# A change to a kernel

A Trainium2 kernel in raw Bass. Each change is traced through the code before it is run; then its result is given, and at the end why.

## The inputs

From the reference program:

~~~python
kernel_name = 'mk_xattn_ffn_d2_seqx_r4_8a31a8'
~~~

The reference program's inputs, by name, type and shape:

~~~text
x: float32 [16, 256, 256]
ctx_768: float32 [16, 256, 192]
mask_BxS_bk0: bool [16, 256]
L0_xattn_q_w: float32 [256, 256]
L0_xattn_q_b: float32 [256]
L0_xattn_kv_w: float32 [192, 512]
L0_xattn_kv_b: float32 [512]
L0_xattn_proj_w: float32 [256, 256]
L0_xattn_proj_b: float32 [256]
L0_ffn_w_gate: float32 [704, 256]
L0_ffn_w_up: float32 [704, 256]
L0_ffn_w_down: float32 [256, 704]
L1_xattn_Wq: float32 [256, 256]
L1_xattn_Wkv: float32 [512, 192]
L1_ffn_ternary_weight: int32 [256, 256]
L1_ffn_bias: float32 [256]
L1_ffn_act_scale: float32 []
~~~

## The kernel

This version passes the check below. Parts that the changes do not touch are left out, as marked.

~~~python
from contextlib import ExitStack
import concourse.bass as bass
from concourse import mybir
F32 = mybir.dt.float32
F16 = mybir.dt.float16
I32 = mybir.dt.int32
U8 = mybir.dt.uint8
ALU = mybir.AluOpType
ACT = mybir.ActivationFunctionType
AX_X = mybir.AxisListType.X
P = 128
B, N, C = 16, 256, 256
CC = 192
H, D = 16, 16
I = 704
BLK = 16
T = N // P
KC = C // P
CK = CC // 2
IC = 6
IP = IC * P
GC = I // 2
HB = 32
ROWS = 4 * D
MROW = 96
MSC = 64.0
SCALE = float(D) ** -0.5
EPS = 1e-5
WS = 64.0
HS = 16.0
# ... lines 31 to 39 stand in the diff
    amax, scale, inv, t1, sh, scaled, sh16, sl16 = [c[:, 0:n] for c in sc]
    wide = lambda a: a.rearrange("p (b k) -> p b k", k=BLK)
    rep = lambda a: a.unsqueeze(2).to_broadcast([P, n, BLK])
    vec = nc.vector
    s_amax = step(vec.tensor_reduce(amax, wide(src), AX_X, ALU.max, apply_absolute_value=True))
    need(s_amax)
    s_scale = step(vec.tensor_scalar(scale, amax, 1.0 / 6.0, 1e-12, ALU.mult, ALU.max))
    need(s_scale)
    s_inv = step(vec.reciprocal(inv, scale))
    s_scaled = step(vec.tensor_scalar(scaled, scale, gain, None, ALU.mult))
    need(s_inv)
    s_xn = step(vec.tensor_tensor(wide(f0), wide(src), rep(inv), ALU.mult))
    need(s_scaled)
    s_t1 = step(vec.scalar_tensor_tensor(t1, scaled, 2.0 ** 15 + 1, scaled, ALU.mult, ALU.subtract))
# ... lines 54 to 70 left out
def two_layers(nc, x, ctx_768, mask, q_w, q_b, kv_w, kv_b, proj_w, proj_b, w_gate, w_up, w_down,
# ... lines 72 to 75 left out
    with ExitStack() as ctx:
        sems = {}
        def sem(name):
            if name not in sems:
                sems[name] = ctx.enter_context(nc.semaphore(name))
            return sems[name]
        def sb(name, shape, dt=F32, stack=ctx):
            return stack.enter_context(nc.sbuf_tensor(name, shape, dt))
        banks = ctx.enter_context(nc.psum_tensor("banks", [P, 8, 512], F32))
        bank = lambda n: banks[:, n, :]
        ident = sb("ident", [P, P])
        ident16 = sb("ident16", [P, P], F16)
        w_q0 = sb("w_q0", [P, 2, KC, C], F16)
        w_q1 = sb("w_q1", [P, 2, KC, C], F16)
        w_pj = sb("w_pj", [P, 2, KC, C], F16)
        w_kv0 = sb("w_kv0", [CK + 1, 2, 2, 2 * C], F16)
        w_kv1 = sb("w_kv1", [CK, 2, 2, 2 * C], F16)
        w_gu = sb("w_gu", [P, 2, KC, 2 * I], F16)
        w_dn = sb("w_dn", [P, 2, IC, C], F16)
        w_t = sb("w_t", [P, KC, C], F16)
        qb = sb("qb", [P, 2])
        pb = sb("pb", [P, C])
        b1 = sb("b1", [P, C])
# ... lines 99 to 104 stand in the diff
        v1_next = sb("v1_next", [P, T, C])
        xb = sb("xb", [P, T, C])
        x1 = sb("x1", [P, T, C])
        x2 = sb("x2", [P, T, C])
        oT = sb("oT", [P, 4, N])
# ... lines 110 to 113 left out
        PER = {"x_loaded": 16, "c_loaded": 16, "m_loaded": 16, "scores_ready": 32, "max_taken": 32,
               "sT_filled": 32, "probs_ready": 32, "pv_done": 8, "o_bank_read": 4,
               "hq_ready": 2, "hid_ready": 4, "o0_rsum": 2, "o1_rsum": 2, "x3_ready": 2, "out_stored": 16, "dve_chain": 40}
        for n in range(SHARED):
            PER[f"misc_filled{n}"] = PER[f"misc_read{n}"] = len(MISC) // SHARED
        for l in (0, 1):
            PER[f"q_stored{l}"] = PER[f"k_stored{l}"] = 16
            PER[f"q_stack{l}"] = PER[f"k_stack{l}"] = 64
            PER[f"m_stack{l}"] = 32
        for s in "PFQL":
            PER[f"{s}_stats"] = PER[f"{s}_mv"] = PER[f"{s}_y"] = 2
# ... lines 125 to 131 stand in the diff
            nat_pj = sb("nat_pj", [P, KC, C], F32, own)
            nat_q1 = sb("nat_q1", [P, KC, C], F32, own)
            nat_kv0 = sb("nat_kv0", [CK + 1, 2, 2 * C], F32, own)
            nat_kv1 = sb("nat_kv1", [P, 4, CC], F32, own)
            nat_gu = [sb(f"nat_gu{n}", [P, IC, C], F32, own) for n in (0, 1)]
# ... lines 137 to 139 left out
            g0 = sb("setup_f0", [P, IC * C], F32, own)
            g1 = sb("setup_f1", [P, IC * C], F32, own)
            g16 = sb("setup_r", [P, IC * C], F16, own)
            parts = sb("setup_parts", [P, 2, IC * C], F16, own)
# ... lines 144 to 147 left out
            def _(sp):
# ... lines 149 to 151 left out
                for name, dst, src in (
                    ("gu0", nat_gu[0][:, 0:IC - 1, :], w_gate[0:whole, :].rearrange("(c p) n -> p c n", p=P)),
                    ("gu0", nat_gu[0][0:I - whole, IC - 1, :], w_gate[whole:I, :]),
                    ("gu1", nat_gu[1][:, 0:IC - 1, :], w_up[0:whole, :].rearrange("(c p) n -> p c n", p=P)),
                    ("gu1", nat_gu[1][0:I - whole, IC - 1, :], w_up[whole:I, :]),
# ... lines 157 to 160 left out
                    ("kv0", nat_kv0[0:CK, :, :], kv_w.rearrange("(c p) n -> p c n", p=CK)),
                    ("kv0", nat_kv0[CK:CK + 1, 0, :], kv_b.unsqueeze(0)),
# ... lines 163 to 165 left out
                    ("vec", b1[:, :], bias1.partition_broadcast(P)),
                    ("vec", asc[:, :], act_scale.partition_broadcast(P)),
                ):
# ... lines 169 to 174 stand in the diff
                             ).then_inc(sem("k_dram_zeroed"), 16)
                sp.wait_ge(sem("k_dram_zeroed"), 16)
                sp.wait_ge(sem("nat_vec"), 64)
            @block.gpsimd
            def _(pool):
                nc.gpsimd.memset(nat_gu[0][:, IC - 1, :], 0.0).then_inc(sem("nat_zeroed"), 1)
                nc.gpsimd.memset(nat_gu[1][:, IC - 1, :], 0.0).then_inc(sem("nat_zeroed"), 1)
# ... lines 182 to 210 left out
            def _(dve):
# ... lines 212 to 220 left out
                def split(w, nat):
                    link(nc.vector.tensor_copy(w[:, 0, :, :], nat))
                    nc.vector.tensor_tensor(w[:, 1, :, :], nat, w[:, 0, :, :], ALU.subtract)
# ... lines 224 to 244 left out
                for n in range(3):
# ... lines 246 to 248 left out
                    fp4_quantize(nc, step, need, src, IC * C // BLK, qsc, g0[:, :], g1[:, :], g16[:, :],
                                 parts[:, 0, :], parts[:, 1, :], WS).then_inc(sem("parts_ready"), 1)
# ... lines 251 to 262 left out
            def _(pe):
                pe.wait_ge(sem("ident_ready"), 2)
                pe.wait_ge(sem("nat_q1"), 16)
                for c in range(KC):
                    for o in range(KC):
                        last = nc.tensor.transpose(bank(0)[:, c * C + o * P:c * C + (o + 1) * P],
                                                   nat_q1[:, o, c * P:(c + 1) * P], ident[:, :])
                last.then_inc(sem("tr32_ready"), 1)
                pe.wait_ge(sem("nat_kv1"), 16)
                for c in range(2):
                    for o in range(4):
                        last = nc.tensor.transpose(banks[0:CK, 1 + c, o * P:(o + 1) * P],
                                                   nat_kv1[:, o, c * CK:(c + 1) * CK], ident[:, :])
                    last.then_inc(sem("tr32_ready"), 1)
                pe.wait_ge(sem("nat_tf_ready"), 1)
                for c in range(KC):
                    for o in range(KC):
                        last = nc.tensor.transpose(bank(3)[:, c * C + o * P:c * C + (o + 1) * P],
                                                   nat_tf[:, o, c * P:(c + 1) * P], ident[:, :])
                last.then_inc(sem("tr32_ready"), 1)
                for n in range(3):
                    pe.wait_ge(sem("parts_ready"), n + 1)
                    for p in range(2):
                        for k in range(2):
                            t16 = bank(4 + (n * 4 + p * 2 + k) % 4).bitcast(F16)
                            for c in range(IC):
                                at = (c * KC + k) * P if n < 2 else (k * IC + c) * P
# ... lines 290 to 297 stand in the diff
        p_yT = sb("p_yT", [P, 2, KC, N], F16)
        q_parts = [sb(f"q_parts{l}", [P, 2, 2, N], F16) for l in (0, 1)]
        k_parts = [sb(f"k_parts{l}", [P, 2, 2, N], F16) for l in (0, 1)]
        negmax = [sb(f"negmax{l}", [P, T, H]) for l in (0, 1)]
        m_parts = [sb(f"m_parts{l}", [P, T, 2, H], F16) for l in (0, 1)]
        m_T = [sb(f"m_T{l}", [2 * H, N], F16) for l in (0, 1)]
        probs = sb("probs", [P, 8, T * N])
        rsum = sb("rsum", [P, T, H])
        o_n = sb("o_n", [P, T, C])
        o_nT = sb("o_nT", [P, 2, KC, N], F16)
        f_y = sb("f_y", [P, T, C])
# ... lines 309 to 315 stand in the diff
        hqT = sb("hqT", [P, 2, IC, N], F16)
        q_y = sb("q_y", [P, T, C])
        q_yT = sb("q_yT", [P, 2, KC, N], F16)
# ... lines 319 to 322 left out
        l_xT = sb("l_xT", [P, KC, N], F16)
# ... lines 324 to 330 left out
        def ready(eng, name, i, k=None):
            per = PER[name]
            eng.wait_ge(sem(name), i * per + (per if k is None else k))
            if eng is nc.sync:
                settle(eng)
        def before(eng, name, i):
            eng.wait_ge(sem(name), i * PER[name])
            if eng is nc.sync:
                settle(eng)
        def settle(eng):
            eng.sem_inc(sem("settled"), 1)
        def bank_of(name):
            return 5 + MISC.index(name) % SHARED
# ... lines 344 to 346 left out
        def filled(ins, name):
            ins.then_inc(sem(f"misc_filled{MISC.index(name) % SHARED}"), 1)
        def wait_filled(eng, name, i):
            at = MISC.index(name)
            ready(eng, f"misc_filled{at % SHARED}", i, at // SHARED + 1)
        def read(ins, name):
            ins.then_inc(sem(f"misc_read{MISC.index(name) % SHARED}"), 1)
        def wait_read(eng, name, i):
            at = MISC.index(name)
            ready(eng, f"misc_read{at % SHARED}", i, at // SHARED + 1)
        O_BANK = 4
        block = ctx.enter_context(nc.Block())
        @block.sync
        def _(sp):
            def store_parts(which, l):
                parts, dram = (q_parts, q_dram) if which == "q" else (k_parts, k_dram)
                sp.dma_start(dram[l].rearrange("c (m h) d t -> (h d) c m t", m=2),
                             parts[l][:, :, :, :]).then_inc(sem(f"{which}_stored{l}"), 16)
            def fill_stack(which, l):
                dram, dst = (q_dram, 0) if which == "q" else (k_dram, 1)
                for s in range(4):
                    c = s // 2 if which == "q" else s % 2
                    sp.dma_start(stacks[l][dst][s * D:(s + 1) * D, :, :],
                                 dram[l][c].rearrange("h d t -> d h t")).then_inc(sem(f"{which}_stack{l}"), 16)
            def load_max(l):
                for c in range(2):
# ... lines 373 to 385 stand in the diff
                before(sp, "m_f_ready", i)
                before(sp, "Q_rstd_m", i)
                with nc.allow_non_contiguous_dma(reason="256 bytes"):
                    sp.dma_start(m_in[:, :], mask[((i + B - 3) & (B - 1)), :].rearrange("(t p) -> p t", p=P)
                                 ).then_inc(sem("m_loaded"), 16)
                ready(sp, "k_stack1", i)
                ready(sp, "k_part_lo1", i)
                store_parts("k", 1)
                ready(sp, "k_part_lo0", i)
                before(sp, "k_stack0", i)
                store_parts("k", 0)
                ready(sp, "k_stored0", i)
                ready(sp, "pv_done", i, 4)
                fill_stack("k", 0)
                ready(sp, "q_part_lo0", i)
                before(sp, "q_stack0", i)
                store_parts("q", 0)
                ready(sp, "q_stored0", i)
                fill_stack("q", 0)
# ... lines 405 to 419 stand in the diff
                sp.wait_ge(sem(f"q_stored{l}"), 16 * (PASSES + 1))
        @block.tensor
        def _(pe):
            def transpose32(name, src, rows, i):
                wait_free(pe, name, i)
                for c in range(2):
                    for t in range(T):
                        last = nc.tensor.transpose(
                            banks[0:rows, bank_of(name), c * N + t * P:c * N + (t + 1) * P],
                            src[:, t, c * rows:(c + 1) * rows], ident[:, :])
                filled(last, name)
            def transpose16(name, srcs, rows, i):
                wait_free(pe, name, i)
                t16 = bank(bank_of(name)).bitcast(F16)
                for n, s in enumerate(srcs):
                    last = nc.tensor.transpose(t16[0:rows, n * P:(n + 1) * P], s, ident16[:, :])
                filled(last, name)
            def product(dst, a, b, chunks):
                terms = [(p_a, p_b, c) for c in chunks for p_a, p_b in ((0, 0), (1, 0), (0, 1))]
                for n, (p_a, p_b, c) in enumerate(terms):
                    last = nc.tensor.matmul(dst, a(p_a, c), b(p_b, c), start=(n == 0), stop=(n == len(terms) - 1))
                return last
            def features(name, w, xT, rows, i):
                wait_free(pe, name, i)
                for m in range(2):
                    last = product(bank(bank_of(name))[:, m * N:(m + 1) * N],
                                   lambda p, c: w[0:rows[c], p, c, m * P:(m + 1) * P],
                                   lambda p, c: xT[0:rows[c], p, c, :], range(2))
                filled(last, name)
            def tokens(name, xT, w, rows, at, i):
                wait_free(pe, name, i)
                for t in range(T):
                    last = product(bank(bank_of(name))[:, t * C:(t + 1) * C],
                                   lambda p, c: xT[0:rows[c], p, c, t * P:(t + 1) * P],
                                   lambda p, c: w[0:rows[c], p, c, at:at + C], range(len(rows)))
# ... lines 455 to 465 stand in the diff
            def scores_t(l, g, i):
                for h in range(4 * g, 4 * g + 4):
                    ready(pe, "probs_ready", i, l * H + h - 1)
                    for c in range(T):
                        last = nc.tensor.matmul(bank(2 + h % 2)[:, c * N:(c + 1) * N],
                                                stacks[l][1][0:MROW + 2, h, c * P:(c + 1) * P],
                                                stacks[l][0][0:MROW + 2, h, :], start=True, stop=True)
                    last.then_inc(sem("sT_filled"), 1)
            def values(l, g, i):
                ready(pe, "probs_ready", i, l * H + 4 * g + 4)
                if g % 2 == 0:
                    ready(pe, "o_bank_read", i, 2 * l + g // 2)
                for c in range(T):
                    for j in range(4):
                        h = 4 * g + j
                        last = nc.tensor.matmul(bank(O_BANK)[j * HB:(j + 1) * HB, (g % 2) * N:(g % 2 + 1) * N],
                                                v_aug[l][:, c, h, :], probs[:, h % 8, c * N:(c + 1) * N],
                                                start=(c == 0), stop=(c == T - 1), skip_group_check=True)
                last.then_inc(sem("pv_done"), 1)
            def o_rows(name, t, i):
                wait_free(pe, name, i)
                for g in range(4):
                    last = nc.tensor.transpose(bank(bank_of(name))[:, g * P:(g + 1) * P],
                                               oT[:, g, t * P:(t + 1) * P], ident[:, :])
                filled(last, name)
            def hidden_t(t, i):
                for p in range(2):
                    transpose16(f"HT{t}" + "hl"[p], [hq[:, t, p, c * P:(c + 1) * P] for c in range(IC)], P, i)
            def gate_up(t, c, i):
                for name, off in ((f"G{t}{c}", 0), (f"U{t}{c}", I)):
                    wait_free(pe, name, i)
                    last = product(bank(bank_of(name))[:, 0:GC],
                                   lambda p, k: f_qT[:, p, k, t * P:(t + 1) * P],
                                   lambda p, k: w_gu[:, p, k, off + c * GC:off + (c + 1) * GC], range(KC))
                    filled(last, name)
            def max_t(name, l, i):
                ready(pe, f"m_parts_ready{l}", i)
# ... lines 503 to 534 stand in the diff
                wait_free(pe, "LF", i)
                for t in range(T):
                    for c in range(KC):
                        last = nc.tensor.matmul(bank(bank_of("LF"))[:, t * C:(t + 1) * C],
# ... lines 539 to 591 stand in the diff
            def exp(l, g, i):
                for h in range(4 * g, 4 * g + 4):
                    at = l * H + h
                    ready(act, "sT_filled", i, at + 1)
                    if h % 4 == 0:
                        ready(act, "pv_done", i, l * 4 + g - 1)
                    nc.scalar.activation(probs[:, h % 8, :], bank(2 + h % 2), ACT.Exp, scale=SCALE
                                         ).then_inc(sem("probs_ready"), 1)
            def copy_o(l, half, i):
                wait_filled(act, "OT1" if l else "RO1", i)
                ready(act, "pv_done", i, 4 * l + 2 * half + 2)
                nc.scalar.activation(oT[:, 2 * half:2 * half + 2, :],
                                     bank(O_BANK).rearrange("p (g n) -> p g n", g=2), ACT.Copy
                                     ).then_inc(sem("o_bank_read"), 1)
            def halves(name, rows=P):
                return banks[0:rows, bank_of(name), :].rearrange("p (c n) -> p c n", c=2)
            def hi_and_full(name, hi, rows, i):
                wait_filled(act, name, i)
                nc.scalar.activation(hi, halves(name, rows), ACT.Copy)
                read(nc.scalar.activation(full[name][0:rows, :, :], halves(name, rows), ACT.Copy), name)
            def copy16(name, dst, src, i):
                wait_filled(act, name, i)
                read(nc.scalar.activation(dst, src(bank(bank_of(name)).bitcast(F16)), ACT.Copy), name)
            def hidden_T(t, i):
                for p in range(2):
                    copy16(f"HT{t}" + "hl"[p], hqT[:, p, :, t * P:(t + 1) * P],
                           lambda b: b[:, 0:IP].rearrange("p (c n) -> p c n", c=IC), i)
            def silu_of(t, c, i):
                ready(act, "hid_ready", i, 2 * t + c - 1)
                wait_filled(act, f"G{t}{c}", i)
# ... lines 622 to 646 stand in the diff
                    for m in range(2):
# ... lines 648 to 674 stand in the diff
                copy_o(1, 1, i)
        @block.gpsimd
        def _(pool):
            def norm(s, dst, i, factor=None):
                x_ = {"P": x_in, "F": x1, "Q": x2, "L": x3}[s]
                ready(pool, f"{s}_mv", i)
                settle(pool)
                nc.gpsimd.tensor_scalar(var_eps[s][:, :], mean_var[s][:, :, 1], EPS, None, ALU.add
                                        ).then_inc(sem(f"{s}_ve"), 1)
                nc.gpsimd.tensor_scalar(neg_mean[s][:, :], mean_var[s][:, :, 0], -1.0, None, ALU.mult
# ... lines 685 to 697 left out
                for t in range(T):
                    nc.gpsimd.tensor_scalar(dst[:, t, :], x_[:, t, :], neg_mean[s][:, t:t + 1], r[:, t:t + 1],
                                            ALU.add, ALU.mult).then_inc(sem(f"{s}_y"), 1)
            def lo_of(name, lo, hi, rows, ready_name, i):
                wait_read(pool, name, i)
                nc.gpsimd.tensor_tensor(lo, full[name][0:rows, :, :], hi, ALU.subtract
                                        ).then_inc(sem(ready_name), 1)
            with pool.Fori(1, PASSES + 1) as i:
                before(pool, "pv_done", i)
                settle(pool)
                nc.gpsimd.tensor_copy(v_aug[1][:, :, :, 0:D],
# ... lines 709 to 737 stand in the diff
            def statistics(s, src, i):
                for t in range(T):
                    nc.vector.bn_stats(stats[s][:, t, :], src[:, t, :]).then_inc(sem(f"{s}_stats"), 1)
                for t in range(T):
                    ready(dve, f"{s}_stats", i, t + 1)
                    settle(dve)
# ... lines 744 to 765 stand in the diff
                nc.vector.reciprocal(rsum[:, t, :], o[:, :, D]).then_inc(sem(f"o{l}_rsum"), 1)
                ready(dve, f"o{l}_rsum", i, t + 1)
                read(nc.vector.tensor_tensor(o_n[:, t, :].rearrange("p (h d) -> p h d", h=H), o[:, :, 0:D],
                                             rsum[:, t, :].unsqueeze(2).to_broadcast([P, H, D]), ALU.mult), name)
            def hidden(t, c, i):
                wait_read(dve, f"G{t}{c}", i)
                wait_filled(dve, f"U{t}{c}", i)
                ins = nc.vector.scalar_tensor_tensor(hid[:, t, c * GC:(c + 1) * GC],
                                                     bank(bank_of(f"U{t}{c}"))[:, 0:GC], 1.0 / WS,
                                                     silu[:, c, :], ALU.mult, ALU.mult)
                read(ins, f"U{t}{c}")
                wait_read(dve, f"U{t}{c}", i)
                dve.sem_inc(sem("hid_ready"), 1)
            with dve.Fori(1, PASSES + 1) as i:
# ... lines 780 to 785 left out
                def quantize_hidden(t):
                    fp4_quantize(nc, step, need, hid[:, t, :], I // BLK, qsc, f0[:, :], f1[:, :], r16[:, :],
# ... lines 788 to 847 stand in the diff
        "L1_xattn_Wkv", "L1_ffn_ternary_weight", "L1_ffn_bias", "L1_ffn_act_scale"]
def kernel(**inputs):
# ... lines 850 to 867 left out
~~~

## The check

Each version is built for the chip and then run in the instruction-level simulator with its race detector on. The run must end, and the outputs must be finite and agree with the reference within bounds. A version can fail by a data race, a semaphore race, a deadlock, NaN or inf, wrong values, a read of memory that it has not written, or a refusal by the build. The simulator fills memory that was never written with NaN and refuses most reads of bytes that still belong to an earlier tile.

## Change 1, to the kernel above

~~~diff
--- before.py
+++ after.py
@@ -31,9 +31,10 @@
 LAG = 3
 PASSES = B + LAG
 MAGIC = 1.5 * 2.0 ** 23
-MISC = """RO0 RO1 K1 V1 CT PX PK PV PQ HT0h HT0l XI LF OT0 OT1 OX HT1h HT1l DN PJ QX Q1 PM FT
-          G00 U00 G01 U01 QM G10 U10 G11 U11""".split()
+MISC = """K1 V1 CT PX RO0 RO1 PK PQ HT0h HT0l PV OT0 OT1 HT1h HT1l OX DN XI LF PJ QX Q1 FT
+          G00 U00 G01 U01 G10 U10 G11 U11 QM PM""".split()
 SHARED = 3
+MAXIMA = [(0, n) for n in range(8)] + [(1, n) for n in range(16)] + [(0, n) for n in range(8, 16)]
 assert len(MISC) % SHARED == 0
 def fp4_quantize(nc, step, need, src, blocks, sc, f0, f1, r16, hi, lo, gain):
     n = blocks
@@ -99,6 +100,8 @@
         asc = sb("asc", [P, 1])
         asc_inv = sb("asc_inv", [P, 1])
         minus_half = sb("minus_half", [P, T])
+        x_in = sb("x_in", [P, T, C])
+        c_in = sb("c_in", [P, T, CC])
         ctxT = sb("ctxT", [CK + 1, 2, 2, N], F16)
         stacks = [[sb(f"{a}_stack{l}", [P, H, N], F16) for a in "qk"] for l in (0, 1)]
         v_aug = [sb(f"v_aug{l}", [P, T, H, HB]) for l in (0, 1)]
@@ -125,7 +128,7 @@
             PER[f"{s}_nm"] = PER[f"{s}_ve"] = PER[f"{s}_rstd"] = 1
         once = ("ctxT_lo k_part_lo1 p_yT_lo k_part_lo0 q_part_lo0 o_nT_lo f_q_ready l_x_ready m_f_ready "
                 "m_part_hi0 m_part_hi1 m_parts_ready0 m_parts_ready1 v_aug1_ready x3b_ready xb_ready "
-                "Q_rstd_m L_rstd_m q_yT_hi q_part_hi1")
+                "Q_rstd_m L_rstd_m q_yT_lo q_part_lo1")
         PER.update((name, 1) for name in once.split())
         with ExitStack() as own:
             nat_q0 = sb("nat_q0", [P, KC, C], F32, own)
@@ -169,6 +172,10 @@
                     sp.dma_start(dst, src).then_inc(sem("nat_" + name), 16)
                 with nc.allow_non_contiguous_dma(reason="256 biases, once"):
                     sp.dma_start(qb[:, :], q_b.rearrange("(c p) -> p c", p=P)).then_inc(sem("nat_vec"), 16)
+                sp.dma_start(x_in[:, :, :], x[0, :, :].rearrange("(t p) c -> p t c", p=P)
+                             ).then_inc(sem("x_loaded"), 16)
+                sp.dma_start(c_in[:, :, :], ctx_768[0, :, :].rearrange("(t p) c -> p t c", p=P)
+                             ).then_inc(sem("c_loaded"), 16)
                 sp.wait_ge(sem("zeros_ready"), 1)
                 sp.dma_start(k_dram[1].rearrange("c h d t -> (c h d t)").rearrange("(p n) -> p n", p=P),
                              stacks[1][0][:, 0:4, :].rearrange("p h n -> p (h n)")
@@ -290,8 +297,6 @@
                                 last = nc.tensor.transpose(t16[:, c * P:(c + 1) * P],
                                                            parts[:, p, at:at + P], ident16[:, :])
                             last.then_inc(sem("tr16_ready"), 1)
-        x_in = sb("x_in", [P, T, C])
-        c_in = sb("c_in", [P, T, CC])
         m_in = sb("m_in", [P, T], U8)
         m_f = sb("m_f", [P, T])
         p_y = sb("p_y", [P, T, C])
@@ -309,7 +314,7 @@
         f_q = sb("f_q", [P, 2, T, C], F16)
         f_qT = sb("f_qT", [P, 2, KC, N], F16)
         silu = sb("silu", [P, 2, GC])
-        full = {n: sb(f"full_{n}", [P, 2, N]) for n in ("K1", "CT", "PX", "PK", "PQ", "OX")}
+        full = {n: sb(f"full_{n}", [P, 2, N]) for n in ("K1", "CT", "PX", "PK", "PQ", "OX", "QX", "Q1")}
         f0 = sb("f0", [P, I])
         f1 = sb("f1", [P, I])
         r16 = sb("r16", [P, I], F16)
@@ -373,13 +378,6 @@
                     sp.dma_start(stacks[l][0][MROW + c:MROW + c + 1, :, :],
                                  m_T[l][c * H:(c + 1) * H, :]).then_inc(sem(f"m_stack{l}"), 16)
             with sp.Fori(1, PASSES + 1) as i:
-                before(sp, "xb_ready", i)
-                before(sp, "P_y", i)
-                sp.dma_start(x_in[:, :, :], x[((i + B - 1) & (B - 1)), :, :].rearrange("(t p) c -> p t c", p=P)
-                             ).then_inc(sem("x_loaded"), 16)
-                before(sp, "ctxT_lo", i)
-                sp.dma_start(c_in[:, :, :], ctx_768[((i + B - 1) & (B - 1)), :, :].rearrange("(t p) c -> p t c", p=P)
-                             ).then_inc(sem("c_loaded"), 16)
                 before(sp, "pv_done", i)
                 before(sp, "k_stored1", i)
                 fill_stack("k", 1)
@@ -405,15 +403,23 @@
                 wait_read(sp, "LF", i)
                 sp.dma_start(out[((i + B - 4) & (B - 1)), :, :].rearrange("(t p) c -> p t c", p=P),
                              res[:, :, :]).then_inc(sem("out_stored"), 16)
-                wait_read(sp, "Q1", i)
+                ready(sp, "q_part_lo1", i)
                 before(sp, "q_stack1", i)
                 store_parts("q", 1)
+                ready(sp, "q_stored1", i)
+                fill_stack("q", 1)
+                ready(sp, "xb_ready", i)
+                sp.dma_start(x_in[:, :, :], x[(i & (B - 1)), :, :].rearrange("(t p) c -> p t c", p=P)
+                             ).then_inc(sem("x_loaded"), 16)
+                sp.dma_start(c_in[:, :, :], ctx_768[(i & (B - 1)), :, :].rearrange("(t p) c -> p t c", p=P)
+                             ).then_inc(sem("c_loaded"), 16)
+                wait_read(sp, "QM", i)
+                load_max(1)
                 wait_read(sp, "PM", i)
                 load_max(0)
-                ready(sp, "q_stored1", i)
-                fill_stack("q", 1)
-                wait_read(sp, "QM", i)
-                load_max(1)
+            sp.wait_ge(sem("x_loaded"), 16 * (PASSES + 2))
+            sp.wait_ge(sem("c_loaded"), 16 * (PASSES + 2))
+            sp.wait_ge(sem("m_stack0"), PER["m_stack0"] * (PASSES + 1))
             sp.wait_ge(sem("out_stored"), 16 * (PASSES + 1))
             for l in (0, 1):
                 sp.wait_ge(sem(f"k_stored{l}"), 16 * (PASSES + 1))
@@ -455,11 +461,11 @@
                 filled(last, name)
             def scores(l, n, i):
                 t, pair = n % T, n // T
-                at = l * 16 + n
+                at = MAXIMA.index((l, n))
                 ready(pe, "max_taken", i, at - 1)
                 for k in range(2):
                     h = 2 * pair + k
-                    last = nc.tensor.matmul(bank(n % 2)[:, k * N:(k + 1) * N],
+                    last = nc.tensor.matmul(bank(at % 2)[:, k * N:(k + 1) * N],
                                             stacks[l][0][0:MROW, h, t * P:(t + 1) * P],
                                             stacks[l][1][0:MROW, h, :], start=True, stop=True)
                 last.then_inc(sem("scores_ready"), 1)
@@ -503,32 +509,40 @@
                 transpose16(name, [m_parts[l][:, t, :, :].rearrange("p c h -> p (c h)") for t in range(T)],
                             2 * H, i)
             with pe.Fori(1, PASSES + 1) as i:
+                features("K1", w_kv1, ctxT, (CK, CK), i)
+                tokens("V1", ctxT, w_kv1, (CK, CK), C, i)
                 before(pe, "m_stack0", i)
                 scores_t(0, 0, i)
-                before(pe, "o_bank_read", i)
-                o_rows("RO0", 0, i)
-                o_rows("RO1", 1, i)
-                before(pe, "ctxT_lo", i)
-                features("K1", w_kv1, ctxT, (CK, CK), i)
-                scores_t(0, 1, i)
-                values(0, 0, i)
-                tokens("V1", ctxT, w_kv1, (CK, CK), C, i)
                 ready(pe, "c_loaded", i)
                 transpose32("CT", c_in, CK, i)
                 ready(pe, "P_y", i)
                 transpose32("PX", p_y, P, i)
+                before(pe, "o_bank_read", i)
+                o_rows("RO0", 0, i)
+                o_rows("RO1", 1, i)
+                scores_t(0, 1, i)
+                values(0, 0, i)
+                ready(pe, "ctxT_lo", i)
+                features("PK", w_kv0, ctxT, (CK + 1, CK), i)
                 scores_t(0, 2, i)
                 values(0, 1, i)
-                ready(pe, "ctxT_lo", i)
-                features("PK", w_kv0, ctxT, (CK + 1, CK), i)
-                tokens("PV", ctxT, w_kv0, (CK + 1, CK), C, i)
+                ready(pe, "p_yT_lo", i)
+                features("PQ", w_q0, p_yT, (P, P), i)
                 scores_t(0, 3, i)
                 values(0, 2, i)
-                ready(pe, "p_yT_lo", i)
-                features("PQ", w_q0, p_yT, (P, P), i)
-                values(0, 3, i)
                 ready(pe, "hq_ready", i, 1)
                 hidden_t(0, i)
+                values(0, 3, i)
+                tokens("PV", ctxT, w_kv0, (CK + 1, CK), C, i)
+                ready(pe, "o_bank_read", i, 2)
+                o_rows("OT0", 0, i)
+                o_rows("OT1", 1, i)
+                ready(pe, "hq_ready", i, 2)
+                hidden_t(1, i)
+                wait_read(pe, "OT1", i)
+                transpose32("OX", o_n, P, i)
+                wait_read(pe, "HT1l", i)
+                tokens("DN", hqT, w_dn, (P,) * IC, 0, i)
                 ready(pe, "l_x_ready", i)
                 transpose16("XI", [l_x[:, t, c * P:(c + 1) * P] for c in range(KC) for t in range(T)], P, i)
                 wait_read(pe, "XI", i)
@@ -539,53 +553,44 @@
                                                 l_xT[:, c, t * P:(t + 1) * P],
                                                 w_t[:, c, :], start=(c == 0), stop=(c == KC - 1))
                 filled(last, "LF")
-                ready(pe, "o_bank_read", i, 2)
-                o_rows("OT0", 0, i)
-                o_rows("OT1", 1, i)
-                wait_read(pe, "OT1", i)
-                transpose32("OX", o_n, P, i)
-                ready(pe, "hq_ready", i, 2)
-                hidden_t(1, i)
+                ready(pe, "o_nT_lo", i)
+                tokens("PJ", o_nT, w_pj, (P, P), 0, i)
                 ready(pe, "k_stack0", i)
                 ready(pe, "q_stack0", i)
                 for n in range(4):
                     scores(0, n, i)
-                wait_read(pe, "HT1l", i)
-                tokens("DN", hqT, w_dn, (P,) * IC, 0, i)
+                ready(pe, "Q_y", i)
+                transpose32("QX", q_y, P, i)
                 for n in range(4, 8):
                     scores(0, n, i)
-                ready(pe, "o_nT_lo", i)
-                tokens("PJ", o_nT, w_pj, (P, P), 0, i)
-                for n in range(8, 12):
-                    scores(0, n, i)
-                ready(pe, "Q_y", i)
-                transpose32("QX", q_y, P, i)
-                for n in range(12, 16):
-                    scores(0, n, i)
-                wait_read(pe, "QX", i)
+                ready(pe, "q_yT_lo", i)
                 features("Q1", w_q1, q_yT, (P, P), i)
-                max_t("PM", 0, i)
                 ready(pe, "f_q_ready", i)
                 transpose16("FT", [f_q[:, p, t, c * P:(c + 1) * P] for p in range(2) for c in range(KC)
                                    for t in range(T)], P, i)
                 wait_read(pe, "FT", i)
-                gate_up(0, 0, i)
                 ready(pe, "k_stack1", i)
-                ready(pe, "q_stack1", i)
-                for n in range(8):
-                    scores(1, n, i)
-                gate_up(0, 1, i)
-                for n in range(8, 16):
-                    scores(1, n, i)
+                for k in range(4):
+                    gate_up(k // 2, k % 2, i)
+                    if k == 0:
+                        ready(pe, "q_stack1", i)
+                    for n in range(4 * k, 4 * k + 4):
+                        scores(1, n, i)
+                for n in range(8, 12):
+                    scores(0, n, i)
                 max_t("QM", 1, i)
-                gate_up(1, 0, i)
-                gate_up(1, 1, i)
+                for n in range(12, 16):
+                    scores(0, n, i)
                 ready(pe, "m_stack1", i)
                 ready(pe, "v_aug1_ready", i)
                 scores_t(1, 0, i)
-                for g in range(1, 4):
-                    scores_t(1, g, i)
-                    values(1, g - 1, i)
+                scores_t(1, 1, i)
+                values(1, 0, i)
+                max_t("PM", 0, i)
+                scores_t(1, 2, i)
+                values(1, 1, i)
+                scores_t(1, 3, i)
+                values(1, 2, i)
                 values(1, 3, i)
         @block.scalar
         def _(act):
@@ -622,25 +627,19 @@
                 read(nc.scalar.activation(silu[:, c, :], bank(bank_of(f"G{t}{c}"))[:, 0:GC], ACT.Silu,
                                           scale=1.0 / WS), f"G{t}{c}")
             with act.Fori(1, PASSES + 1) as i:
-                exp(0, 0, i)
                 before(act, "k_stored1", i)
                 hi_and_full("K1", k_parts[1][:, 0, :, :], P, i)
-                exp(0, 1, i)
                 wait_filled(act, "V1", i)
                 ready(act, "v_aug1_ready", i)
                 read(nc.scalar.activation(v1_next[:, :, :], halves("V1"), ACT.Copy), "V1")
+                exp(0, 0, i)
                 hi_and_full("CT", ctxT[0:CK, 0, :, :], CK, i)
                 hi_and_full("PX", p_yT[:, 0, :, :], P, i)
+                exp(0, 1, i)
+                before(act, "k_stored0", i)
+                hi_and_full("PK", k_parts[0][:, 0, :, :], P, i)
                 exp(0, 2, i)
                 copy_o(0, 0, i)
-                before(act, "k_stored0", i)
-                hi_and_full("PK", k_parts[0][:, 0, :, :], P, i)
-                exp(0, 3, i)
-                ready(act, "pv_done", i, 4)
-                wait_filled(act, "PV", i)
-                read(nc.scalar.activation(v_aug[0][:, :, :, 0:D],
-                                          bank(bank_of("PV")).rearrange("p (t h d) -> p t h d", t=T, h=H),
-                                          ACT.Copy), "PV")
                 before(act, "q_stored0", i)
                 wait_filled(act, "PQ", i)
                 for dst in (q_parts[0][:, 0, :, :], full["PQ"]):
@@ -648,27 +647,28 @@
                         ins = nc.scalar.activation(dst[:, m, :], bank(bank_of("PQ"))[:, m * N:(m + 1) * N],
                                                    ACT.Identity, bias=qb[:, m:m + 1])
                 read(ins, "PQ")
+                exp(0, 3, i)
                 hidden_T(0, i)
                 copy_o(0, 1, i)
+                wait_filled(act, "PV", i)
+                read(nc.scalar.activation(v_aug[0][:, :, :, 0:D],
+                                          bank(bank_of("PV")).rearrange("p (t h d) -> p t h d", t=T, h=H),
+                                          ACT.Copy), "PV")
+                hidden_T(1, i)
+                hi_and_full("OX", o_nT[:, 0, :, :], P, i)
                 copy16("XI", l_xT[:, :, :].rearrange("p c n -> p (c n)"), lambda b: b[:, 0:KC * N], i)
-                hi_and_full("OX", o_nT[:, 0, :, :], P, i)
-                hidden_T(1, i)
-                wait_filled(act, "QX", i)
-                nc.scalar.activation(q_yT[:, 0, :, :], halves("QX"), ACT.Copy).then_inc(sem("q_yT_hi"), 1)
+                hi_and_full("QX", q_yT[:, 0, :, :], P, i)
                 before(act, "q_stored1", i)
-                wait_filled(act, "Q1", i)
-                nc.scalar.activation(q_parts[1][:, 0, :, :], halves("Q1"), ACT.Copy).then_inc(sem("q_part_hi1"), 1)
+                hi_and_full("Q1", q_parts[1][:, 0, :, :], P, i)
+                copy16("FT", f_qT[:, :, :, :].rearrange("p a c n -> p (a c n)"), lambda b: b, i)
+                for k in range(4):
+                    silu_of(k // 2, k % 2, i)
+                before(act, "m_stack1", i)
+                copy16("QM", m_T[1][:, :], lambda b: b[0:2 * H, 0:N], i)
+                exp(1, 0, i)
+                exp(1, 1, i)
                 before(act, "m_stack0", i)
                 copy16("PM", m_T[0][:, :], lambda b: b[0:2 * H, 0:N], i)
-                copy16("FT", f_qT[:, :, :, :].rearrange("p a c n -> p (a c n)"), lambda b: b, i)
-                silu_of(0, 0, i)
-                silu_of(0, 1, i)
-                before(act, "m_stack1", i)
-                copy16("QM", m_T[1][:, :], lambda b: b[0:2 * H, 0:N], i)
-                silu_of(1, 0, i)
-                silu_of(1, 1, i)
-                exp(1, 0, i)
-                exp(1, 1, i)
                 exp(1, 2, i)
                 copy_o(1, 0, i)
                 exp(1, 3, i)
@@ -709,29 +709,31 @@
                                       v1_next[:, :, :].rearrange("p t (h d) -> p t h d", h=H)
                                       ).then_inc(sem("v_aug1_ready"), 1)
                 norm("P", p_y, i)
+                lo_of("K1", k_parts[1][:, 1, :, :], k_parts[1][:, 0, :, :], P, "k_part_lo1", i)
+                lo_of("CT", ctxT[0:CK, 1, :, :], ctxT[0:CK, 0, :, :], CK, "ctxT_lo", i)
+                lo_of("PX", p_yT[:, 1, :, :], p_yT[:, 0, :, :], P, "p_yT_lo", i)
+                lo_of("PK", k_parts[0][:, 1, :, :], k_parts[0][:, 0, :, :], P, "k_part_lo0", i)
                 wait_read(pool, "RO1", i)
                 for t in range(T):
                     nc.gpsimd.tensor_tensor(x3[:, t, :], x2[:, t, :], o_n[:, t, :], ALU.add
                                             ).then_inc(sem("x3_ready"), 1)
-                lo_of("K1", k_parts[1][:, 1, :, :], k_parts[1][:, 0, :, :], P, "k_part_lo1", i)
-                lo_of("CT", ctxT[0:CK, 1, :, :], ctxT[0:CK, 0, :, :], CK, "ctxT_lo", i)
+                lo_of("PQ", q_parts[0][:, 1, :, :], q_parts[0][:, 0, :, :], P, "q_part_lo0", i)
                 norm("L", l_y, i, asc_inv[:, 0:1].to_broadcast([P, T]))
-                lo_of("PX", p_yT[:, 1, :, :], p_yT[:, 0, :, :], P, "p_yT_lo", i)
+                lo_of("OX", o_nT[:, 1, :, :], o_nT[:, 0, :, :], P, "o_nT_lo", i)
                 for t in range(T):
                     ins = nc.gpsimd.tensor_tensor(x3b[:, t, :], x3[:, t, :], b1[:, :], ALU.add)
                 ins.then_inc(sem("x3b_ready"), 1)
-                lo_of("PK", k_parts[0][:, 1, :, :], k_parts[0][:, 0, :, :], P, "k_part_lo0", i)
-                lo_of("PQ", q_parts[0][:, 1, :, :], q_parts[0][:, 0, :, :], P, "q_part_lo0", i)
-                lo_of("OX", o_nT[:, 1, :, :], o_nT[:, 0, :, :], P, "o_nT_lo", i)
                 ready(pool, "m_loaded", i)
                 settle(pool)
                 nc.gpsimd.tensor_copy(m_f[:, :], m_in[:, :]).then_inc(sem("m_f_ready"), 1)
                 ready(pool, "m_f_ready", i)
                 norm("Q", q_y, i, m_f[:, :])
                 norm("F", f_y, i)
+                lo_of("QX", q_yT[:, 1, :, :], q_yT[:, 0, :, :], P, "q_yT_lo", i)
                 for t in range(T):
                     ins = nc.gpsimd.tensor_tensor(xb[:, t, :], x_in[:, t, :], pb[:, :], ALU.add)
                 ins.then_inc(sem("xb_ready"), 1)
+                lo_of("Q1", q_parts[1][:, 1, :, :], q_parts[1][:, 0, :, :], P, "q_part_lo1", i)
         @block.vector
         def _(dve):
             chain = [0]
@@ -744,22 +746,19 @@
                     nc.vector.bn_aggr(mean_var[s][:, t, :], stats[s][:, t, :]).then_inc(sem(f"{s}_mv"), 1)
             def maxima(l, n, i):
                 t, pair = n % T, n // T
-                ready(dve, "scores_ready", i, l * 16 + n + 1)
+                at = MAXIMA.index((l, n))
+                ready(dve, "scores_ready", i, at + 1)
                 nc.vector.tensor_reduce(negmax[l][:, t, 2 * pair:2 * pair + 2],
-                                        bank(n % 2).rearrange("p (h k) -> p h k", h=2), AX_X, ALU.max,
+                                        bank(at % 2).rearrange("p (h k) -> p h k", h=2), AX_X, ALU.max,
                                         negate=True).then_inc(sem("max_taken"), 1)
             def max_parts(l, i):
-                ready(dve, "max_taken", i, 16 + 16 * l)
+                ready(dve, "max_taken", i, MAXIMA.index((l, 15)) + 1)
                 nc.vector.tensor_scalar(m_parts[l][:, :, 0, :], negmax[l][:, :, :], 1.0 / MSC, None, ALU.mult
                                         ).then_inc(sem(f"m_part_hi{l}"), 1)
                 ready(dve, f"m_part_hi{l}", i)
                 nc.vector.scalar_tensor_tensor(m_parts[l][:, :, 1, :], negmax[l][:, :, :], 1.0 / MSC,
                                                m_parts[l][:, :, 0, :], ALU.mult, ALU.subtract
                                                ).then_inc(sem(f"m_parts_ready{l}"), 1)
-            def lo_of(name, lo, hi, hi_ready, i):
-                ready(dve, hi_ready, i)
-                read(nc.vector.tensor_tensor(
-                    lo, bank(bank_of(name)).rearrange("p (c n) -> p c n", c=2), hi, ALU.subtract), name)
             def outputs(name, t, l, i):
                 wait_filled(dve, name, i)
                 o = bank(bank_of(name)).rearrange("p (h c) -> p h c", c=HB)
@@ -788,60 +787,50 @@
                                  hq[:, t, 0, 0:I], hq[:, t, 1, 0:I], HS).then_inc(sem("hq_ready"), 1)
                 ready(dve, "x_loaded", i)
                 statistics("P", x_in, i)
+                quantize_hidden(0)
                 for t in range(T):
                     outputs(f"RO{t}", t, 1, i)
-                quantize_hidden(0)
+                quantize_hidden(1)
                 ready(dve, "x3_ready", i)
                 statistics("L", x3, i)
-                quantize_hidden(1)
+                for t in range(T):
+                    outputs(f"OT{t}", t, 0, i)
                 ready(dve, "L_y", i)
                 need(step(nc.vector.tensor_scalar(l_y[:, :, :], l_y[:, :, :], MAGIC, -MAGIC, ALU.add, ALU.add)))
                 nc.vector.tensor_scalar(l_x[:, :, :], l_y[:, :, :], -127.0, 127.0, ALU.max, ALU.min
                                         ).then_inc(sem("l_x_ready"), 1)
+                wait_filled(dve, "DN", i)
+                read(nc.vector.scalar_tensor_tensor(
+                    x2[:, :, :].rearrange("p t c -> p (t c)"), bank(bank_of("DN")), 1.0 / (WS * HS),
+                    x1[:, :, :].rearrange("p t c -> p (t c)"), ALU.mult, ALU.add), "DN")
+                wait_read(dve, "DN", i)
+                statistics("Q", x2, i)
                 wait_filled(dve, "LF", i)
                 ready(dve, "x3b_ready", i)
                 before(dve, "out_stored", i)
                 read(nc.vector.scalar_tensor_tensor(
                     res[:, :, :].rearrange("p t c -> p (t c)"), bank(bank_of("LF")), asc[:, 0:1],
                     x3b[:, :, :].rearrange("p t c -> p (t c)"), ALU.mult, ALU.add), "LF")
-                for t in range(T):
-                    outputs(f"OT{t}", t, 0, i)
-                for n in range(4):
-                    maxima(0, n, i)
-                wait_filled(dve, "DN", i)
-                read(nc.vector.scalar_tensor_tensor(
-                    x2[:, :, :].rearrange("p t c -> p (t c)"), bank(bank_of("DN")), 1.0 / (WS * HS),
-                    x1[:, :, :].rearrange("p t c -> p (t c)"), ALU.mult, ALU.add), "DN")
-                wait_read(dve, "DN", i)
-                statistics("Q", x2, i)
-                for n in range(4, 8):
-                    maxima(0, n, i)
                 wait_filled(dve, "PJ", i)
                 read(nc.vector.tensor_tensor(x1[:, :, :], xb[:, :, :],
                                              bank(bank_of("PJ")).rearrange("p (t c) -> p t c", t=T), ALU.add), "PJ")
                 wait_read(dve, "PJ", i)
                 statistics("F", x1, i)
-                for n in range(8, 12):
+                for n in range(8):
                     maxima(0, n, i)
-                lo_of("QX", q_yT[:, 1, :, :], q_yT[:, 0, :, :], "q_yT_hi", i)
-                for n in range(12, 16):
-                    maxima(0, n, i)
-                max_parts(0, i)
-                lo_of("Q1", q_parts[1][:, 1, :, :], q_parts[1][:, 0, :, :], "q_part_hi1", i)
                 ready(dve, "F_y", i)
                 fp4_quantize(nc, step, need, f_y[:, :, :].rearrange("p t c -> p (t c)"), T * C // BLK, qsc,
                              f0[:, 0:T * C], f1[:, 0:T * C], r16[:, 0:T * C],
                              f_q[:, 0, :, :].rearrange("p t c -> p (t c)"),
                              f_q[:, 1, :, :].rearrange("p t c -> p (t c)"), 1.0).then_inc(sem("f_q_ready"), 1)
-                for n in range(8):
-                    maxima(1, n, i)
-                hidden(0, 0, i)
-                hidden(0, 1, i)
+                for k in range(4):
+                    for n in range(4 * k, 4 * k + 4):
+                        maxima(1, n, i)
+                    hidden(k // 2, k % 2, i)
+                max_parts(1, i)
                 for n in range(8, 16):
-                    maxima(1, n, i)
-                max_parts(1, i)
-                hidden(1, 0, i)
-                hidden(1, 1, i)
+                    maxima(0, n, i)
+                max_parts(0, i)
                 assert chain[0] == PER["dve_chain"], chain[0]
 _INS = ["x", "ctx_768", "mask_BxS_bk0", "L0_xattn_q_w", "L0_xattn_q_b", "L0_xattn_kv_w", "L0_xattn_kv_b",
         "L0_xattn_proj_w", "L0_xattn_proj_b", "L0_ffn_w_gate", "L0_ffn_w_up", "L0_ffn_w_down", "L1_xattn_Wq",
~~~

### Trace

1. Hunks in order.
- `MISC` is reordered (bank = 5 + index % 3) and `MAXIMA` is added.
- `x_in` and `c_in` move ahead of the setup stack.
- `q_yT_hi`/`q_part_hi1` become `q_yT_lo`/`q_part_lo1`.
- Setup preloads `x[0]` and `ctx_768[0]` on `x_loaded`/`c_loaded`.
- `full` gains `QX` and `Q1`.
- SP loses the head loads, gains tail loads of index `i`, loads maxima last and gains final waits.
- `scores`/`maxima` use banks `at % 2`.
- PE, ACT, GpSimd and DVE bodies are reordered. The QX and Q1 low parts move from DVE to GpSimd.

2. Space. The two `full` tiles add 2*2*256*4 = 4096 bytes. The move adds 2048 + 1536 bytes only while setup tiles live. The printed persistent tiles come to about 95 KB and the printed loop tiles to about 76 KB, against roughly 208 KiB usable (the Trainium skill, SBUF). Some tiles are left out, but known shapes put the unseen ones near 23 KB, so the margin is wide.

3. `MISC` has 23 + 10 = 33 names, 11 per bank. Bank 5: K1 PX PK HT0l OT1 OX LF Q1 U00 G10 U11. Bank 6: V1 RO0 PQ PV HT1h DN PJ FT G01 U10 QM. Bank 7: CT RO1 HT0h OT0 HT1l XI QX G00 U01 G11 PM. PE fills K1, V1, CT, PX, RO0, RO1, PK, PQ, HT0, PV, OT, HT1, OX, DN, XI, LF, PJ, QX, Q1, FT, gates, QM, PM, which is list order. `wait_free` is left out; the per-bank counts fit this order.

4. Do load counts match? `ready(x_loaded, i)` waits 16i + 16, so pass 1 needs 32: a starting 16 plus the preload. The priming lines are left out, but `out_stored` ending at `16 * (PASSES + 1)` with one store per pass implies a starting 16. Pass i then sees 16 + 16 + 16(i-1), exactly the wait. The final total is `16 * (PASSES + 2)`. Index: pass 1 uses batch 0, and pass i loads batch i for pass i+1, as the old `i + B - 1` gave.

5. Can the tail load overwrite `x_in` or `c_in` too soon? SP does `ready(sp, "xb_ready", i)`. The pool raises it after `norm("P")`, which waited `P_mv` (DVE's read), and after lo PX, which waited for PX to be read and so for `P_y`. For `c_in`, the pool's lo CT waits for ACT's read of CT, which follows PE's transposes. Every reader is ordered.

6. PE opens with `features("K1", ...)` and no `before(pe, "ctxT_lo", i)`. Is the low half ready? In pass i-1 PE itself ran `ready(pe, "ctxT_lo", i)` before PK, so it is known. In pass 1 `ctxT` holds what setup left; those lines are not printed, and the old head read the same prior contents. The overwrite: ACT writes `ctxT` after CT is filled, and PE issues CT after V1; TensorE matmuls complete in program order.

7. Maxima. PE order is (0,0..7) at 0-7, (1,0..15) at 8-23, (0,8..15) at 24-31, and DVE takes the same order. `scores` at value `at` waits `at - 1` maxima, so the bank's earlier tenant at `at - 2` is done. At 0 it waits 32i - 1, covering entry 30 of the last pass. `max_parts(1)` waits 24 and `max_parts(0)` waits 32; both counts cover their last entry.

8. Deadlock in the first half. PE K1, V1, group 0, CT, PX, RO. RO1 in bank 7 needs CT read, which ACT does after exp(0,0); that scoring is already issued. PQ needs RO0 read by DVE, after `quantize_hidden(0)`, which has no PE input. `values(0, 2)` needs `o_bank_read` 1: ACT's `copy_o(0, 0)` follows exp(0,2) and needs RO1 filled and `pv_done` 2, both earlier on PE. HT0h needs RO1 read. `values(0, 3)` needs exp(0,3), which ACT runs before `hidden_T(0)`. No cycle appears.

9. The dropped `ready(act, "pv_done", i, 4)` before the PV copy: `copy_o(0, 1)` just before waits 4*0 + 2 + 2 = 4. `v_aug[0]` is free.

10. Middle. DVE's OT outputs overwrite `o_n`, which the pool reads for `x3`; DVE first waits `x3_ready` for both halves. HT1l needs OT0 read, which follows statistics L; `x3` needs only RO1 read and earlier low parts, so it arrives. `l_x_ready` follows `L_y`; XI takes HT1l's bank and LF takes OX's. DN is consumed after `l_x`, and PE fills DN before XI, so no cross wait closes.

11. QX and Q1. The pool reaches lo QX after norm F, which needs `F_mv` from DVE, issued before any maxima. PE's `scores(0, 4..7)` needs only DVE maxima. PE waits `q_yT_lo` before Q1, which covers the high half through the pool's `wait_read`. Is `full["QX"]` reused early? PE saw `q_yT_lo` before Q1, so next pass's ACT write, behind QX filled, is ordered. `full["Q1"]` and `q_parts[1]`: the pool raises `q_part_lo1`, SP stores, and ACT waits `before(act, "q_stored1", i)`. GpSimd reads only SBUF here, as it must.

12. `xb`: the pool writes it after `F_mv`, hence after DVE's PJ read. DVE's next read follows `x_loaded`, which SP issues after `xb_ready`, so the value is present.

13. Gates. G10 in bank 5 needs U00 read by `hidden(0, 0)`, after maxima(1,0..3), whose scores PE issued at k = 0. G11 needs U01 read by `hidden(0, 1)`, after maxima(1,4..7), issued at k = 1. `silu_of` for (1,0) needs one hidden done. PE's `q_stack1` wait sits after gate_up(0,0); SP gets there after LF is read and lo Q1 is done, neither behind that gate.

14. Tail. QM needs `max_parts(1)`, after `hidden(1, 1)`; U11 is filled already. SP raises `m_stack1` after the `xb_ready` loads, which do not depend on PE's later work. PM comes after `values(1, 0)`; ACT copies it between exp(1,1) and exp(1,2). PE needs exp(1,1) for scores_t(1,2), and PM's input needs `scores(0, 15)`, issued earlier. `load_max(0)` writes rows 96-97 after PE's last first-layer `scores_t` of the pass, while `scores` reads rows 0 to 95. The next pass waits `before(pe, "m_stack0", i)`.

15. Weighing. No fault was found on the printed lines. The riskiest new access is the tail load into `x_in`/`c_in`, closed by `ready(sp, "xb_ready", i)`. What remains open is the unseen priming and `wait_free`, with which every printed count agrees. The forecast is a pass.

Verdict before the run: it passes the check (chance of passing: 86 in 100).

### Result

The version passed the check.

## Why change 1 passed

A near version failed with a semaphore race:

~~~text
SemaphoreRace: The program ends on core 0 but no engine of the core is ordered after these semaphore increments. Wait for each on core 0 before the program ends (a plain Pool drain also waits for Pool's own DMAs):
  semaphore $126 m_stack0: SP (I-596) (incremented it to 624), SP (I-597) (incremented it to 640)
~~~

From that version to this one:

~~~diff
--- before.py
+++ after.py
@@ -420,4 +420,5 @@
             sp.wait_ge(sem("x_loaded"), 16 * (PASSES + 2))
             sp.wait_ge(sem("c_loaded"), 16 * (PASSES + 2))
+            sp.wait_ge(sem("m_stack0"), PER["m_stack0"] * (PASSES + 1))
             sp.wait_ge(sem("out_stored"), 16 * (PASSES + 1))
             for l in (0, 1):
~~~

The easiest place to break was the end of the program. The change moves `load_max(0)` behind `load_max(1)`, so its two DMAs become the last that SP issues in each pass. PE and ACT wait for `m_stack0` only with `before(pe, "m_stack0", i)` and `before(act, "m_stack0", i)`, which cover a pass's increments in the next pass, and after pass 19 no next pass exists.

`sp.wait_ge(sem("m_stack0"), PER["m_stack0"] * (PASSES + 1))` closes this: 32 * 20 = 640. The near version lacks only that line. Its message names the last pass's two SP increments, to 624 and 640, and states the rule: some engine of the core must be ordered after each of these DMA increments before the program ends. `m_stack1` needs no such line, because PE runs `ready(pe, "m_stack1", i)` in the same pass.

The earlier kernel had no final `m_stack0` wait either. There, `fill_stack("q", 1)` and `load_max(1)` followed on the SP queue, and PE waited for both.

Within a pass, the new `x_in` and `c_in` loads stand behind `ready(sp, "xb_ready", i)`, which follows the last readers.

The trace in hindsight. The forecast was right. Step 14 came nearest: it closes `load_max(0)` with "The next pass waits `before(pe, "m_stack0", i)`", which holds for every pass but the last, and it does not follow the increments to 624 and 640. Step 1 mentions "final waits", but step 4 checks the total only for `x_loaded`/`c_loaded`. Steps 5, 7, 8, 11 and 13 close the reordering risks from printed lines. Steps 3, 4 and 6 lean on left-out `wait_free`, priming and setup lines, and step 2 on an estimate of unseen tiles; the simulator pass settles the doubts of steps 3, 4 and 6 for this version in the simulator only.

To carry over. When a reordering makes a DMA the last one in a loop body and its semaphore is awaited only in the next pass, check for a wait after the loop whose value equals the final count.
